# A change to a kernel

A Trainium2 kernel in Tile. Each change is traced through the code before it is run; then its result is given, and at the end why.

## The reference

~~~python
import numpy as np
import jax
import jax.numpy as jnp
def _softmax(x, axis=-1):
    return jax.nn.softmax(x, axis=axis)
def _gelu(x):
    return jax.nn.gelu(x, approximate=True)
def _silu(x):
    return jax.nn.silu(x)
def _sigmoid(x):
    return jax.nn.sigmoid(x)
def _layernorm(x, axis=-1, eps=1e-05):
    m = jnp.mean(x, axis=axis, keepdims=True)
    v = jnp.var(x, axis=axis, keepdims=True)
    return (x - m) / jnp.sqrt(v + eps)
def _scatter_add(tgt, idx, src, axis=0):
    return tgt.at[idx].add(src)
def _segment_sum(src, seg, n):
    return jax.ops.segment_sum(src, seg, n)
kernel_name = 'mk_seq_postln_d1_jaxref_r4_0c7530'
def setup_inputs(seed: int=0):
    np.random.seed(seed)
    _w = jnp.asarray
    def _L0_attn_setup():
        import jax, jax.numpy as jnp
        import numpy as np
        B, T, D = (1, 1024, 256)
        H, KD, VD = (16, 64, 64)
        MIN_THETA, MAX_THETA = (1.0, 10000.0)
        def _sin_cos(t, d, dtype):
            half = d // 2
            p = jnp.arange(half, dtype=dtype) / (half - 1)
            thetas = MIN_THETA * (MAX_THETA / MIN_THETA) ** p
            pos = jnp.arange(t, dtype=dtype)[:, None] / thetas[None, :]
            return (jnp.sin(pos), jnp.cos(pos))
        def _rope(x, sin, cos):
            d = x.shape[-1] // 2
            x_hi, x_lo = (x[..., :d], x[..., d:])
            y_lo = x_lo * cos + x_hi * sin
            y_hi = x_hi * cos - x_lo * sin
            return jnp.concatenate([y_lo, y_hi], axis=-1)
        key = jax.random.key(seed)
        k0, k1, k2 = jax.random.split(key, 3)
        x = jax.random.normal(k0, (B, T, D), dtype=jnp.float32)
        W_in = jax.random.normal(k1, ((2 * KD + VD) * H, D), dtype=jnp.float32) * 0.02
        b_in = jnp.zeros(((2 * KD + VD) * H,), dtype=jnp.float32)
        W_out = jax.random.normal(k2, (D, H * VD), dtype=jnp.float32) * 0.02
        b_out = jnp.zeros((D,), dtype=jnp.float32)
        return {'x': x, 'W_in': W_in, 'b_in': b_in, 'W_out': W_out, 'b_out': b_out}
    _L0_attn_in = _L0_attn_setup()
    def _L0_ffn_setup():
        import jax, jax.numpy as jnp
        import numpy as np
        N_EXPERTS = 16
        TOP_K = int(N_EXPERTS * 0.2)
        EPS = 1e-12
        key = jax.random.key(seed)
        ks = jax.random.split(key, 6)
        B, T, D, H, E = (4, 256, 256, 512, N_EXPERTS)
        x = jax.random.normal(ks[0], (B, T, D), dtype=jnp.float32)
        gate = jax.random.normal(ks[1], (D, E), dtype=jnp.float32)
        W1 = jax.random.normal(ks[2], (E, D, H), dtype=jnp.float32) * (1.0 / np.sqrt(D))
        b1 = jax.random.normal(ks[3], (E, H), dtype=jnp.float32) * 0.02
        W2 = jax.random.normal(ks[4], (E, H, D), dtype=jnp.float32) * (1.0 / np.sqrt(H))
        b2 = jax.random.normal(ks[5], (E, D), dtype=jnp.float32) * 0.02
        return {'x': x, 'gate': gate, 'W1': W1, 'b1': b1, 'W2': W2, 'b2': b2}
    _L0_ffn_in = _L0_ffn_setup()
    _d = {'L0_attn_x': _L0_attn_in['x'], 'L0_attn_W_in': _L0_attn_in['W_in'], 'L0_attn_b_in': _L0_attn_in['b_in'], 'L0_attn_W_out': _L0_attn_in['W_out'], 'L0_attn_b_out': _L0_attn_in['b_out'], 'L0_ffn_gate': _L0_ffn_in['gate'], 'L0_ffn_W1': _L0_ffn_in['W1'], 'L0_ffn_b1': _L0_ffn_in['b1'], 'L0_ffn_W2': _L0_ffn_in['W2'], 'L0_ffn_b2': _L0_ffn_in['b2']}
    _x0 = _d['L0_attn_x']
    _d['L0_attn_x'] = jax.random.normal(jax.random.fold_in(jax.random.key(seed), 1), (4, 1024, 256), dtype=_x0.dtype)
    del _x0
    return _d
def reference(L0_attn_x, L0_attn_W_in, L0_attn_b_in, L0_attn_W_out, L0_attn_b_out, L0_ffn_gate, L0_ffn_W1, L0_ffn_b1, L0_ffn_W2, L0_ffn_b2):
    def _L0_attn_ref(x, W_in, b_in, W_out, b_out):
        import jax, jax.numpy as jnp
        import numpy as np
        B, T, D = (1, 1024, 256)
        H, KD, VD = (16, 64, 64)
        MIN_THETA, MAX_THETA = (1.0, 10000.0)
        def _sin_cos(t, d, dtype):
            half = d // 2
            p = jnp.arange(half, dtype=dtype) / (half - 1)
            thetas = MIN_THETA * (MAX_THETA / MIN_THETA) ** p
            pos = jnp.arange(t, dtype=dtype)[:, None] / thetas[None, :]
            return (jnp.sin(pos), jnp.cos(pos))
        def _rope(x, sin, cos):
            d = x.shape[-1] // 2
            x_hi, x_lo = (x[..., :d], x[..., d:])
            y_lo = x_lo * cos + x_hi * sin
            y_hi = x_hi * cos - x_lo * sin
            return jnp.concatenate([y_lo, y_hi], axis=-1)
        b, t, _ = x.shape
        proj = x @ W_in.T + b_in
        i1, i2 = (KD * H, 2 * KD * H)
        q = proj[..., :i1].reshape(b, t, H, KD).transpose(0, 2, 1, 3)
        k = proj[..., i1:i2].reshape(b, t, H, KD).transpose(0, 2, 1, 3)
        v = proj[..., i2:].reshape(b, t, H, VD).transpose(0, 2, 1, 3)
        sin, cos = _sin_cos(t, KD, x.dtype)
        q = _rope(q, sin, cos)
        k = _rope(k, sin, cos)
        scale = 1.0 / np.sqrt(KD)
        att = jnp.einsum('bhqd,bhkd->bhqk', q, k) * jnp.asarray(scale, x.dtype)
        mask = jnp.tril(jnp.ones((t, t), dtype=bool))
        att = jnp.where(mask[None, None], att, jnp.asarray(-jnp.inf, x.dtype))
        att = jax.nn.softmax(att, axis=-1)
        y = jnp.einsum('bhqk,bhkd->bhqd', att, v)
        y = y.transpose(0, 2, 1, 3).reshape(b, t, H * VD)
        return y @ W_out.T + b_out
    def _L0_ffn_ref(x, gate, W1, b1, W2, b2):
        import jax, jax.numpy as jnp
        import numpy as np
        N_EXPERTS = 16
        TOP_K = int(N_EXPERTS * 0.2)
        EPS = 1e-12
        raw_gate = jax.nn.softmax(jnp.einsum('btd,de->bte', x, gate), axis=-1)
        _, topk_idx = jax.lax.top_k(raw_gate, TOP_K)
        mask = jax.nn.one_hot(topk_idx, raw_gate.shape[-1], dtype=raw_gate.dtype).sum(axis=2)
        gate_topk = mask * raw_gate
        gate_topk = gate_topk / jnp.maximum(jnp.sum(jnp.abs(gate_topk), axis=-1, keepdims=True), EPS)
        hidden = jax.nn.relu(jnp.einsum('btd,edh->bteh', x, W1) + b1)
        expert_out = jnp.einsum('bteh,ehd->bted', hidden, W2) + b2
        return jnp.einsum('bte,bted->btd', gate_topk, expert_out)
    x = L0_attn_x
    x = _layernorm(x + _L0_attn_ref(x, L0_attn_W_in, L0_attn_b_in, L0_attn_W_out, L0_attn_b_out), axis=-1)
    x = _layernorm(x + _L0_ffn_ref(x, L0_ffn_gate, L0_ffn_W1, L0_ffn_b1, L0_ffn_W2, L0_ffn_b2), axis=-1)
    return x
_drawn_inputs = setup_inputs
def setup_inputs(seed=0):
    import zlib
    import numpy as np
    out = dict(_drawn_inputs(seed))
    spreads = {'L0_attn_b_in': (0.0, 0.1), 'L0_attn_b_out': (0.0, 0.1)}
    factors = {'L0_ffn_b1': 5.124, 'L0_ffn_b2': 3.541}
    for name, (base, spread) in spreads.items():
        noise = np.random.default_rng([zlib.crc32(name.encode()), seed]).standard_normal(out[name].shape)
        drawn = base * np.exp(spread * noise) if base else spread * noise
        out[name] = jnp.asarray(drawn.astype(out[name].dtype))
    for name, factor in factors.items():
        out[name] = (out[name] * factor).astype(out[name].dtype)
    return out
~~~

## The kernel

This version passes the check below. Parts that the changes do not touch are left out, as marked.

~~~python
from contextlib import ExitStack
import numpy as np
import concourse.bass as bass
import concourse.tile as tile
from concourse import mybir
from concourse._compat import with_exitstack
from concourse.bass import ds, ts
from concourse.masks import make_causal_mask, make_identity
FP = mybir.dt.float32
I32 = mybir.dt.int32
AF = mybir.ActivationFunctionType
ALU = mybir.AluOpType
AX = mybir.AxisListType
PSUM = bass.MemoryType.PSUM
NO_SYNC = mybir.DependencyInfo(mybir.DependencyClass.NoSync, mybir.DependencyReason.DATA)
P = 128
B, T, D = 4, 1024, 256
H, KD = 16, 64
NP = H // 2
HF = H * KD
DC = D // P
TC = T // P
NG = T // 512
NT = B * T
E, TOPK, FF = 16, 3, 512
FC = FF // P
NTC = NT // P
NTB = NT // 512
LN_EPS = 1e-5
GATE_EPS = 1e-12
BIG = 1e30
S_BITS = 8
# ... lines 33 to 39 stand in the diff
NHUSUAL = E // 2
NUSUAL = NL1 + NL2 + NHUSUAL
W2_AT = DC * FF
B1_AT = W2_AT + FC * D
B2_AT = B1_AT + FC
WROW = B2_AT + D
SCALE = -0.125
def layernorm(nc, pool, acc, c0, n, eps_t):
# ... lines 48 to 54 stand in the diff
    nc.scalar.activation(std, mv[:, :, 1], AF.Sqrt, bias=eps_t)
    rstd = pool.tile([P, n], FP, tag=f"ln_rstd{n}")
# ... lines 57 to 67 stand in the diff
    with ExitStack() as ctx:
        def pool(name, bufs, **kw):
            return ctx.enter_context(tc.tile_pool(name=name, bufs=bufs, **kw))
        xp = pool("a_x", 3)
        wp = pool("a_w", 2)
        rp = pool("a_rope", 1)
# ... lines 74 to 82 left out
        ps_s = pool("ps_s", 4, space=PSUM)
        ps_y = pool("ps_y", 4, space=PSUM)
        xT_v = xT.rearrange("b (c p) t -> b p c t", p=P)
        x_v = x.rearrange("b (c p) d -> b p c d", p=P)
        late = tc.keep_in_program_order
        xts, accs = {}, {}
        def load_x(b, g):
# ... lines 90 to 97 stand in the diff
            return nc.sync.dma_start(out=wqk[n], in_=w_qk[n % NP])
        def load_v(n):
            wv[n] = wp.tile([P, DC, 2 * P], FP, tag="wv", name="wv")
            return nc.sync.dma_start(out=wv[n], in_=w_v[n % NP // 2])
        def load_o(n):
            wo[n] = wop.tile([P, D], FP, tag="wo", name="wo")
            return nc.sync.dma_start(out=wo[n], in_=w_outT[ts(n % NP, P)])
# ... lines 105 to 119 left out
        bo = cp.tile([P, D], FP, tag="bo")
        def load_rest():
            late(nc.sync.dma_start(out=bv, in_=b_v))
            late(nc.sync.dma_start(out=bo, in_=b_out.partition_broadcast(P)))
# ... lines 124 to 144 stand in the diff
                in_=zero.unsqueeze(1).to_broadcast([P, T * D // (P * 512), 512]),
            ))
        rot = {}
        raws, swps = {}, {}
        def project(n, i, g, kind=None):
            b, p = divmod(n, NP)
            if i == 0:
                half = rot[n, 0, g] = qkp.tile([P, 512], FP, tag=f"rotq{g}", name="rotq")
                part = raw = qkp.tile([P, 512], FP, tag="rawq", name="rawq")
                whole = True
            else:
                whole = (n, 1) in rot
# ... lines 157 to 160 left out
                part = raw[:, ts(g, 512)]
            ps = ps_s.tile([P, 512], FP, tag="s", name="pp")
# ... lines 163 to 205 left out
                vds[n // 2] = v_d.tile([NG, 2, 32, 2, 4, 2 * P], FP, tag="v_d", name="v_d")
# ... lines 207 to 263 left out
        order = {}
        def after(i, kind):
            tc.add_manual_dep(i.ins, order[kind].ins.name, NO_SYNC, reason="issue order")
# ... lines 267 to 277 left out
        def turn(n, i, hh, h, kind):
            if n not in turned:
                turned[n] = (
                    tp.tile([P, 2, 4, 29, 32], FP, tag="first", name="t_first"),
                    tp.tile([P, 2, 4, 13, 32], FP, tag="last", name="t_last"),
                )
            n_j = min(4, i + 1 - 4 * h)
            order["turn"] = router.on_dve = after(nc.vector.transpose(
                turned[n][h][:, hh, :, ds(i - 4 * h, n_j, step=7 - 4 * h), :],
                probs[n, i, hh][:, ds(512 * h, n_j * P)].rearrange("p (j u q) -> p u j q", u=4, q=32),
            ), kind)
        st = {}
# ... lines 290 to 307 left out
        def close(n):
# ... lines 309 to 315 left out
            st[n] = yT.rearrange("p i a q -> p (i a q)")
        def out(n, h):
            ps = ps_s.tile([P, 2, D], FP, tag="s", name="oo")
            for v in range(2):
                nc.tensor.matmul(
# ... lines 321 to 327 stand in the diff
        for i, g in ((1, 0), (1, 1), (0, 1), (0, 0)):
            project(0, i, g)
        rotate(0, 1)
        rotate(0, 0, 1)
# ... lines 332 to 338 stand in the diff
        with tc.manual_schedule(engines={mybir.EngineType.PE}):
            for n in range(n_pairs + 2):
                b, p = divmod(n, NP)
                if n == 2:
                    load_router()
# ... lines 344 to 349 stand in the diff
                        ends = scores(n, chunks[k])
                    m, kk = divmod(n * n_slots + k - 2, n_slots)
                    rows = [(qc, h) for h in (1, 0) for qc in chunks[kk] if qc >= 4 * h]
                    def turns(last):
                        qc, h = rows.pop(0)
                        for hh in range(2 if one_of(m) else 0):
                            turn(m, qc, hh, h, last)
                            last = "turn"
                        return last
                    if k == 2:
                        last = turns(last)
                    if k in (2, 5) and ahead:
                        project(n + 1, 0, int(k == 2), last)
                        last = "part"
# ... lines 364 to 402 left out
                        values(m, 2 * (n % 2) + k - 3)
                    if k in (1, 2) and n == 0:
                        values(0, k - 1)
# ... lines 406 to 415 stand in the diff
                            b - 1, accs[b - 1], ps_s, "s", ps_s, "s"
                        )
# ... lines 418 to 444 stand in the diff
        nc = self.nc
        def const(name, shape, pool=self.kp):
            a = self.given[name]
            t = pool.tile(shape, FP, tag=name, name=name)
# ... lines 449 to 459 stand in the diff
        self.gate_sb = self.kp.tile([P, DC, E], FP, tag="gate", name="gate_sb")
        late(nc.sync.dma_start(
            out=self.gate_sb, in_=self.given["gate"].rearrange("(c p) e -> p c e", p=P)
        ))
        c["ones"] = self.kp.tile([P, P], FP, tag="ones", name="ones")
        nc.vector.memset(c["ones"], 1.0)
        c["base_blk"] = self.kp.tile([P, E], FP, tag="base_blk", name="base_blk")
        nc.vector.tensor_scalar_mul(c["base_blk"], c["base"], 1.0 / S)
        self.at = self.kp.tile([P, E], FP, tag="at", name="at")
# ... lines 469 to 482 stand in the diff
        lg = rp.tile(full, FP, tag="lg", name="lg")
        st = {}
        def bc(t):
            return t.unsqueeze(2).to_broadcast(full)
        def turn(tb):
            t = rp.tile([P, DC, 512], FP, tag="x2T", name="x2T")
            for c in range(DC):
                ps = ps_t.tile([P, 512], FP, tag=t_tag, name="x2_ps")
                for u in range(4):
                    nc.tensor.transpose(ps[:, ts(u, P)], acc[:, tb * 4 + u, ts(c, P)], self.ident)
                if c % 2:
                    nc.vector.tensor_copy(t[:, c, :], ps)
                else:
                    nc.scalar.copy(t[:, c, :], ps)
            st["x2T"] = t
        def logits(tb):
            ps = ps_p.tile([P, 4, E], FP, tag=p_tag, name="lg_ps")
# ... lines 500 to 508 left out
        def choose():
# ... lines 510 to 518 left out
            gr = rp.tile([P, TOPK, TC], FP, tag="gr", name="gr")
            tmp = rp.tile(full, FP, tag="tmp", name="tmp")
            picks = rp.tile(full, FP, tag="picks", name="picks")
            hots = []
            rank_b = self.consts["rank"].unsqueeze(1).to_broadcast(full)
            for r in range(TOPK):
                hot = rp.tile(full, FP, tag=f"hot{r}", name=f"hot{r}")
# ... lines 526 to 533 stand in the diff
                    nc.vector.tensor_tensor(picks, picks, hot, ALU.add)
                if r < TOPK - 1:
                    nc.vector.scalar_tensor_tensor(lg, hot, -3e38, lg, ALU.mult, ALU.add)
                nc.vector.tensor_tensor(tmp, hot, pr, ALU.mult)
                nc.vector.tensor_reduce(gr[:, r, :], tmp, AX.X, ALU.add)
                hots.append(hot)
            nc.vector.tensor_tensor(s, gr[:, 0, :], gr[:, 1, :], ALU.add)
# ... lines 541 to 555 stand in the diff
                nc.tensor.matmul(
                    ps[:, i, :, :], lhsT=self.consts[k], rhs=st["picks"], start=True, stop=True
                )
            tot = rp.tile([P, E, TC], FP, tag="tot", name="tot")
            nc.vector.tensor_copy(tot, ps[:, 1, :, :].rearrange("p c e -> p e c"))
            slot = rp.tile(full, FP, tag="slot", name="slot")
            nc.vector.tensor_copy(slot, ps[:, 0, :, :])
# ... lines 563 to 573 left out
            nc.vector.tensor_tensor(self.at, upto[:, :, TC - 1], shift, ALU.add)
            nc.vector.tensor_tensor(slot, slot, tot.rearrange("p e c -> p c e"), ALU.add)
            slots = rp.tile([P, TOPK, TC], I32, tag="slots", name="slots")
            for r in range(TOPK):
                nc.vector.tensor_tensor(st["tmp"], st["hots"][r], slot, ALU.mult)
                nc.vector.tensor_reduce(st["m"], st["tmp"], AX.X, ALU.add)
                nc.vector.tensor_copy(slots[:, r, :], st["m"])
# ... lines 581 to 600 stand in the diff
        return cnt
    def blocks(self, cnt, tag, bits=S_BITS):
        nc = self.nc
        i = self.rp.tile([P, E], I32, tag="int", name="int")
# ... lines 605 to 612 left out
    def upto(self, n, tag):
        nc, g = self.nc, n.shape[1]
        incl = self.kp.tile([P, g], FP, tag=tag + "i", name=tag + "i")
        nc.vector.tensor_tensor_scan(incl, n, self.zeros[:, :g], 0.0, ALU.add, ALU.add)
        excl = self.kp.tile([P, g], FP, tag=tag + "e", name=tag + "e")
        nc.vector.tensor_tensor(excl, incl, n, ALU.subtract)
        return incl, excl
# ... lines 620 to 626 stand in the diff
        nc.vector.tensor_tensor(rise[:, : g - 1], step[:, 1:], step[:, : g - 1], ALU.subtract)
# ... lines 628 to 655 stand in the diff
        nc.vector.tensor_scalar_min(et, et, float(g - 1))
        if g > E:
            over = rp.tile([P, NL2], FP, tag="over", name="over")[:, :n_tiles]
            nc.vector.tensor_scalar(over, et, float(E), -float(E), ALU.is_ge, ALU.mult)
# ... lines 660 to 681 stand in the diff
        self.nc.vector.tensor_scalar_max(out, out, 0.0)
        self.nc.vector.tensor_tensor(out, out, n, ALU.min)
        return out
    def first_list(self):
        full = self.blocks(self.count(), "full")
        incl, excl = self.upto(full, "f")
        out = self.tiles(0, NL1, self.consts["base_blk"], incl, excl, S)
        self.done = self.taken(excl, full, NL1, "done")
        return out
    def second_lists(self):
        nc, kp = self.nc, self.kp
        cnt = self.count()
        nc.vector.tensor_scalar_add(cnt, cnt, float(P - 1))
        n = kp.tile([P, 2 * E], FP, tag="items", name="items")
        start = kp.tile([P, 2 * E], FP, tag="start", name="start")
        whole, odd = n[:, :E], n[:, E:]
        half = self.blocks(cnt, "rest", S_BITS - 1)
        pairs = self.blocks(cnt, "pairs")
        nc.vector.scalar_tensor_tensor(odd, pairs, -2.0, half, ALU.mult, ALU.add)
        nc.vector.tensor_tensor(whole, pairs, self.done, ALU.subtract)
        nc.vector.tensor_tensor(start[:, :E], self.consts["base_blk"], self.done, ALU.add)
        nc.vector.tensor_tensor(start[:, E:], self.consts["base_blk"], pairs, ALU.add)
        incl, excl = self.upto(n, "r")
        wide = self.tiles(1, NL2, start, incl, excl, S)
        done = self.taken(excl, n, NL2, "gone")
        nc.vector.tensor_tensor(start, start, done, ALU.add)
        nc.vector.tensor_scalar_mul(start, start, float(SH))
        nc.vector.tensor_tensor(n, n, done, ALU.subtract)
        nc.vector.tensor_scalar_mul(whole, whole, float(SH))
        incl, excl = self.upto(n, "s")
# ... lines 712 to 725 stand in the diff
        yp = pool("m_y", 8)
        op = pool("m_out", NTC // 4)
# ... lines 728 to 731 left out
        ps_r = pool("ps_r", 1, space=PSUM)
        wall_v = wall.rearrange("(e p) r -> e p r", p=P)
        st = {}
        lists = [first, None, None]
        order = [(0, i) for i in range(NL1)]
# ... lines 737 to 741 left out
        def of(t):
            k, i = order[t]
            return lists[k], i
        def halves(t):
            return 1 if order[t][0] == 2 else SH
        def sums_of(t):
# ... lines 748 to 770 stand in the diff
                for h in range(nh):
# ... lines 772 to 780 stand in the diff
            for f0 in range(0, FC, per):
                ps = ps_h.tile([P, per, n], FP, tag="h")
                for f in range(f0, f0 + per):
                    for c in range(DC):
                        nc.tensor.matmul(
                            ps[:, f - f0, :], lhsT=w[:, ds(c * FF + f * P, P)], rhs=xg[:, c, :n],
                            start=(c == 0), stop=(c == DC - 1),
                        )
                for f in range(f0, f0 + per):
                    nc.scalar.activation(
                        hid[:, f, :n], ps[:, f - f0, :], AF.Relu, bias=w[:, ds(B1_AT + f, 1)]
# ... lines 792 to 799 stand in the diff
                for f in range(FC):
                    nc.tensor.matmul(
                        ps[:, h, :], lhsT=hid[:, f, ts(h, P)], rhs=w[:, ds(W2_AT + f * D, D)],
                        start=(f == 0), stop=(f == FC - 1),
                    )
            y = yp.tile([P, SH, D], FP, tag="y")
            nc.vector.tensor_tensor(
                y[:, :nh], ps[:, :nh],
                w[:, ds(B2_AT, D)].unsqueeze(1).to_broadcast([P, nh, D]), ALU.add,
            )
# ... lines 810 to 820 stand in the diff
                    tc.declare_no_dep(
# ... lines 822 to 842 stand in the diff
        res = [op.tile([P, 4, D], FP, tag="r", name="res") for _ in range(n_k)]
        def first_sums():
            for k, r in enumerate(res):
# ... lines 846 to 863 stand in the diff
                        expert_out(t - 1)
                    hidden(t)
                    for go in side.get(t, []):
                        go()
                    if t0 < t < t1 - 1:
# ... lines 869 to 876 left out
        def statistics(k):
# ... lines 878 to 881 left out
            stats = sp.tile([P, 4, 6], FP, tag="o_stats", name="o_stats")
# ... lines 883 to 891 left out
        def scale(k):
            r, rstd, mv = res[k], rstds[k], mvs[k]
# ... lines 894 to 902 left out
        with tc.manual_schedule(engines={mybir.EngineType.DVE, mybir.EngineType.Activation}):
# ... lines 904 to 906 left out
                    scale(k - 1)
            scale(n_k - 1)
# ... lines 909 to 915 stand in the diff
    ap_ = ctx.enter_context(tc.tile_pool(name="acc", bufs=2))
    ident = cp.tile([P, P], FP, tag="ident")
    make_identity(nc, ident)
    eps_t = cp.tile([P, 1], FP, tag="eps")
    nc.vector.memset(eps_t, LN_EPS)
# ... lines 921 to 941 stand in the diff
    thetas = np.float32(1.0) * np.float32(10000.0) ** p
    pos = np.arange(T, dtype=np.float32)[:, None] / thetas[None, :]
    sin, cos = np.sin(pos).T, np.cos(pos).T
    return (
        np.ascontiguousarray(np.concatenate([cos] * 4), dtype=np.float32),
        np.ascontiguousarray(np.concatenate([sin, -sin] * 2), dtype=np.float32),
    )
def expert_rows(w1, b1, w2, b2):
    rows = [
# ... lines 951 to 955 left out
    return np.concatenate(rows, axis=2).reshape(E * P, WROW)
def kernel(**inputs):
# ... lines 958 to 963 left out
    given = {
# ... lines 965 to 968 left out
        "b_qk": b_in[: 2 * HF].reshape(2, NP, P).transpose(2, 0, 1),
        "b_v": b_in[2 * HF :].reshape(NP, P).T,
        "w_outT": i["L0_attn_W_out"].T,
        "b_out": i["L0_attn_b_out"],
        "cos": cos_t,
        "sin": sin_t,
# ... lines 975 to 984 stand in the diff
    nc = bacc.Bacc("TRN2", target_bir_lowering=False, num_devices=1)
    arrays, args = {}, []
    for name, a in given.items():
        a = np.ascontiguousarray(a)
        arrays[f"in_{name}_dram"] = a
        args.append(
            nc.dram_tensor(f"in_{name}_dram", a.shape, mybir.dt.from_np(a.dtype), kind="ExternalInput").ap()
        )
    args.append(nc.dram_tensor("out_0_dram", (B, T, D), FP, kind="ExternalOutput").ap())
# ... lines 994 to 997 left out
~~~

## The check

Each version is built for the chip and then run in the instruction-level simulator with its race detector on. The run must end, and the outputs must be finite and agree with the reference within bounds. A version can fail by a data race, a semaphore race, a deadlock, NaN or inf, wrong values, a read of memory that it has not written, or a refusal by the build. The simulator fills memory that was never written with NaN and refuses most reads of bytes that still belong to an earlier tile. Tile gives a tile its slot at its first write; tiles of one tag take their slots in the order in which the code first writes them, while other ready work may be reordered; a deadlock over slots is found when the kernel is built. The race detector takes semaphore waits and drains, with what follows from them, as order. Queue order serves between TensorE's matmuls and transposes, except in the row-tile case below; on another engine it does not order a compute instruction's write after an earlier compute instruction's read, whatever the distance. It also counts as data races, when nothing orders them, two engines on one PSUM bank and 32-partition quadrant, reads included; two matmuls from different row tiles of one tiling mode into one bank and quadrant; and two Pool instructions in which different Q7 cores both read or both write the same 16 partitions, the cores being counted from each operand's start partition. A wait on an engine's compute instruction covers its earlier compute instructions. Most reads of SBUF or PSUM bytes last written under another tensor's name are refused, padding included.

## Change 1, to the kernel above

~~~diff
--- before.py
+++ after.py
@@ -33,7 +33,9 @@
 S = 1 << S_BITS
 SH = S // P
 REG = NT // S
-NBLK = E * REG + 1
+NBLK = E * (REG + 1) + 1
+DX = D + 8
+ID, GT, RK = D, D + 2, D + 5
 NL1 = -(-(TOPK * (NT - T) - E * (S - 1)) // S)
 NL2 = TOPK * NT // S - NL1
 NHALF = (TOPK * NT + E * (P - 1)) // P - TOPK * NT // P
@@ -48,7 +50,7 @@
     stats = pool.tile([P, n, 6], FP, tag=f"ln_stats{n}")
     mv = pool.tile([P, n, 2], FP, tag=f"ln_mv{n}")
     for i in range(n):
-        nc.vector.bn_stats(stats[:, i, :], acc[:, c0 + i, :])
+        nc.vector.bn_stats(stats[:, i, :], acc[:, c0 + i, :D])
     for i in range(n):
         nc.vector.bn_aggr(mv[:, i, :], stats[:, i, :])
     std = pool.tile([P, n], FP, tag=f"ln_std{n}")
@@ -57,11 +59,11 @@
     nc.vector.reciprocal(rstd, std)
     for i in range(n):
         nc.vector.tensor_scalar(
-            acc[:, c0 + i, :], acc[:, c0 + i, :], mv[:, i, 0:1], rstd[:, i : i + 1],
+            acc[:, c0 + i, :D], acc[:, c0 + i, :D], mv[:, i, 0:1], rstd[:, i : i + 1],
             ALU.subtract, ALU.mult,
         )
 def attention(
-    tc, ap_, ident, eps_t, zero, router, x_a, x_b, sums, v_d,
+    tc, ap_, ident, eps_t, zero, router, sums, v_d,
     x, xT, w_qk, w_v, b_qk, b_v, w_outT, b_out, cos_t, sin_t,
 ):
     nc = tc.nc
@@ -90,8 +92,8 @@
             xts[b, g] = xp.tile([P, DC, 512], FP, tag="xT", name="xT")
             return nc.sync.dma_start(out=xts[b, g], in_=xT_v[b, :, :, ts(g, 512)])
         def load_acc(b):
-            accs[b] = ap_.tile([P, TC, D], FP, tag="acc", name="acc")
-            late(nc.sync.dma_start(out=accs[b], in_=x_v[b]))
+            accs[b] = ap_.tile([P, TC, DX], FP, tag="acc", name="acc")
+            late(nc.sync.dma_start(out=accs[b][:, :, :D], in_=x_v[b]))
         wqk, wv, wo = {}, {}, {}
         def load_qk(n):
             wqk[n] = wp.tile([P, DC, 2, P], FP, tag="wqk", name="wqk")
@@ -124,21 +126,21 @@
             load_acc(0)
         def load_router():
             router.start(late)
-            for d in (x_b, *sums):
+            for d in sums:
                 late(nc.sync.dma_start(
                     out=d[NT:].rearrange("(p h) d -> p (h d)", p=P), in_=zero
                 ))
         def residual(b, h):
-            a = accs[b][:, ts(h, TC // 2), :]
+            a = accs[b][:, ts(h, TC // 2), :D]
             after(nc.gpsimd.tensor_tensor(
                 a, a, bo.unsqueeze(1).to_broadcast([P, TC // 2, D]), ALU.add,
             ), "divide")
         def normalise(b, small):
             layernorm(nc, small, accs[b], 0, TC, eps_t)
-            for d in ([x_a] if b < B - 1 else []) + [x_b, sums[0]]:
-                nc.sync.dma_start(
-                    out=d[ds(b * T, T)].rearrange("(c p) d -> p c d", p=P), in_=accs[b]
-                )
+            nc.sync.dma_start(
+                out=sums[0][ds(b * T, T)].rearrange("(c p) d -> p c d", p=P),
+                in_=accs[b][:, :, :D],
+            )
             late(nc.sync.dma_start(
                 out=sums[1][ds(b * T, T)].rearrange("(p c) d -> p (c d)", p=P)
                 .rearrange("p (k n) -> p k n", n=512),
@@ -321,7 +323,7 @@
                     ps[:, v, :], lhsT=st[n][:, ts(2 * h + v, P)], rhs=wo[n],
                     start=True, stop=True,
                 )
-            return accs[n // NP][:, ds(2 * h, 2), :], ps
+            return accs[n // NP][:, ds(2 * h, 2), :D], ps
         chunks = [(7,), (6,), (5,), (4,), (3, 2), (1, 0)]
         n_slots = len(chunks)
         n_pairs = B * NP
@@ -332,7 +334,7 @@
         for cc in (2, 3):
             values(0, cc)
         load_rest()
-        plan = {}
+        plan, ahead_plan = {}, {}
         first = []
         def one_of(n):
             return 0 <= n < n_pairs
@@ -344,6 +346,8 @@
                 for k in range(n_slots):
                     here, before, ahead = (one_of(n + i) for i in (0, -1, 1))
                     part, ends, last = None, [], "scores"
+                    for go in ahead_plan.pop((n, k), []):
+                        go()
                     if k == 2 and before:
                         product(n - 1, 1)
                     if here:
@@ -406,10 +410,12 @@
                     if k in (0, 4):
                         if n < 2 and k == 4 * (1 - n):
                             residual(0, n)
-                        if p == NP - 1 and b + 1 < B:
-                            residual(b + 1, k // 4)
+                        if p == 0 and 0 < b < B:
+                            residual(b, k // 4)
                     for go in plan.pop((n, k), []):
                         go()
+                    if k == 2 and p == NP - 1 and b + 1 < B:
+                        load_acc(b + 1)
                     if k == 1 and p == 1 and 0 < b < B:
                         normalise(b - 1, sp)
                         steps, place, scatters = router.batch(
@@ -418,27 +424,26 @@
                         for i, go in enumerate(steps):
                             plan[n + i // 2, (3, 5, 1, 3)[i]] = [go]
                         plan[n + 2, 3] = [place]
-                        for i in range(3):
-                            for slot, c0, c1 in ((0, 0, 2), (1, 2, 4), (5, 4, 8)):
-                                plan[n + 3 + i, slot] = scatters[8 * i + c0 : 8 * i + c1]
+                        at = [(n + 2 + i, i2, 1) for i, i2 in ((0, 4), (0, 5))]
+                        at += [(n + 3 + i // 6, i % 6, 1) for i in range(18)]
+                        at += [(n + 3 + i // 2, 2 * (i % 2), 0) for i in range(4)]
+                        for (m, slot, end), go in zip(sorted(at), scatters):
+                            (plan if end else ahead_plan).setdefault((m, slot), []).append(go)
                         if b == B - 1:
-                            plan[n + 6, 1] = [lambda: first.extend(router.first_list())]
-                            plan[n + 6, 3] = [
-                                lambda: first[1](router.on_dve), lambda: first[2](ps_s, "s")
-                            ]
+                            plan.setdefault((n + 6, 1), []).append(
+                                lambda: first.extend(router.first_list())
+                            )
                 if b + 1 < B:
-                    if p == 3:
-                        load_acc(b + 1)
                     if p == 4:
                         late(load_x(b + 1, 0))
                     if p == 6:
                         late(load_x(b + 1, 1))
-            assert not plan
-        return first[0], accs[B - 1], lambda small: normalise(B - 1, small)
+            assert not plan and not ahead_plan
+        return first, accs[B - 1], lambda small: normalise(B - 1, small)
 class Router:
-    def __init__(self, tc, ctx, ident, given, table):
+    def __init__(self, tc, ctx, ident, given, xs):
         self.tc, self.nc = tc, tc.nc
-        self.ident, self.given, self.table = ident, given, table
+        self.ident, self.given, self.xs = ident, given, xs
         self.kp = ctx.enter_context(tc.tile_pool(name="r_keep", bufs=1))
         self.rp = ctx.enter_context(tc.tile_pool(name="r_tmp", bufs=1))
     def start(self, late):
@@ -449,11 +454,9 @@
             late(nc.sync.dma_start(out=t, in_=a.partition_broadcast(P) if len(a.shape) == 1 else a))
             return t
         c = self.consts = {
-            "dump": const("dump", [P, S], self.rp),
             "rank": const("rank", [P, E]),
             "base": const("base", [P, E]),
             "tile": const("tile", [P, NL2]),
-            "part": const("part", [P, 1]),
             "tok": const("tok", [P, NTC]),
             "tri": const("tri", [P, P]),
         }
@@ -469,14 +472,7 @@
         nc.vector.tensor_copy(self.at, c["base"])
         self.zeros = self.kp.tile([P, E * TC], FP, tag="zeros", name="zeros")
         nc.vector.memset(self.zeros, 0.0)
-        rows = self.rp.tile([P, S, 2], FP, tag="rows", name="blank")
-        nc.vector.memset(rows[:, :, 1], 0.0)
-        nc.vector.tensor_copy(rows[:, :, 0], c["dump"])
-        flat = rows.rearrange("p q j -> p (q j)")
-        blocks = self.table.rearrange("(k q) j -> k (q j)", q=S)
-        for k in range(0, NBLK, P):
-            n = min(P, NBLK - k)
-            late(nc.sync.dma_start(out=blocks[k : k + n], in_=flat[:n]))
+        late(nc.sync.dma_start(out=self.xs[(NBLK - 1) * S :], in_=self.given["pad"]))
     def batch(self, b, acc, ps_t, t_tag, ps_p, p_tag):
         nc, rp, kp, tc = self.nc, self.rp, self.kp, self.tc
         full = [P, TC, E]
@@ -526,8 +522,9 @@
                 nc.vector.tensor_reduce(m, lg, AX.X, ALU.max)
                 nc.vector.tensor_tensor(hot, lg, bc(m), ALU.is_equal)
                 nc.vector.tensor_tensor(hot, hot, rank_b, ALU.mult)
-                nc.vector.tensor_reduce(m, hot, AX.X, ALU.max)
-                nc.vector.tensor_tensor(hot, rank_b, bc(m), ALU.is_equal)
+                best = acc[:, :, RK + r]
+                nc.vector.tensor_reduce(best, hot, AX.X, ALU.max)
+                nc.vector.tensor_tensor(hot, rank_b, bc(best), ALU.is_equal)
                 if r == 0:
                     nc.vector.tensor_copy(picks, hot)
                 else:
@@ -541,15 +538,15 @@
             nc.vector.tensor_tensor(s, s, gr[:, 2, :], ALU.add)
             nc.vector.tensor_scalar_max(s, s, GATE_EPS)
             nc.vector.reciprocal(s, s)
-            pair = rp.tile([P, TOPK, TC, 2], FP, tag="pair", name="pair", bufs=2)
             nc.vector.tensor_tensor(
-                pair[:, :, :, 1], gr, s.unsqueeze(1).to_broadcast([P, TOPK, TC]), ALU.mult
+                acc[:, :, GT : GT + TOPK].rearrange("p c r -> p r c"), gr,
+                s.unsqueeze(1).to_broadcast([P, TOPK, TC]), ALU.mult,
             )
             nc.vector.tensor_copy(
-                pair[:, :, :, 0],
-                self.consts["tok"][:, ts(b, TC)].unsqueeze(1).to_broadcast([P, TOPK, TC]),
-            )
-            st.update(m=m, tmp=tmp, picks=picks, hots=hots, pair=pair)
+                acc[:, :, ID:GT],
+                self.consts["tok"][:, ts(b, TC)].unsqueeze(2).to_broadcast([P, TC, GT - ID]),
+            )
+            st.update(m=m, tmp=tmp, picks=picks, hots=hots)
         def place():
             ps = ps_p.tile([P, 2, TC, E], FP, tag=p_tag, name="cnt_ps")
             for i, k in enumerate(("tri", "ones")):
@@ -581,20 +578,22 @@
             st["slots"] = slots
         def scatter(c, r):
             i = nc.gpsimd.indirect_dma_start(
-                out=self.table,
+                out=self.xs,
                 out_offset=bass.IndirectOffsetOnAxis(ap=st["slots"][:, r, c : c + 1], axis=0),
-                in_=st["pair"][:, r, c, :], in_offset=None,
-            )
-            tc.declare_no_dep(
-                i.ins, group=f"scatter{b}", reason="the entries of two scatters differ"
-            )
-            tc.add_to_no_dep_group(f"scatter{b}", i.ins)
+                in_=acc[:, c, :], in_offset=None,
+            )
+            self.apart(i, f"scatter{b}", "two tokens of an expert have two rows")
             tc.add_manual_dep(
                 i.ins, self.behind.ins.name, NO_SYNC, reason="issue order"
             )
+            if b == B - 1:
+                self.behind = i
         return [
             lambda: turn(0), lambda: logits(0), lambda: turn(1), lambda: logits(1),
         ], place, [lambda c=c, r=r: scatter(c, r) for c in range(TC) for r in range(TOPK)]
+    def apart(self, i, group, reason):
+        self.tc.declare_no_dep(i.ins, group=group, reason=reason)
+        self.tc.add_to_no_dep_group(group, i.ins)
     def count(self):
         cnt = self.rp.tile([P, E], FP, tag="cnt", name="cnt")
         self.nc.vector.tensor_tensor(cnt, self.at, self.consts["base"], ALU.subtract)
@@ -620,7 +619,7 @@
     def tiles(self, k, n_tiles, start, incl, excl, q):
         nc, rp, kp = self.nc, self.rp, self.kp
         g, n_blk = start.shape[1], NBLK * S // q
-        qh = q // P
+        full = [P, n_tiles, g]
         step = rp.tile([P, 2 * E], FP, tag="step", name="step")[:, :g]
         nc.vector.tensor_tensor(step, start, excl, ALU.subtract)
         rise = rp.tile([P, 2 * E], FP, tag="rise", name="rise")[:, :g]
@@ -628,28 +627,11 @@
         nc.vector.tensor_scalar(
             rise[:, g - 1 :], step[:, g - 1 :], -1.0, 4.0 * n_blk, ALU.mult, ALU.add
         )
-        past = rp.tile([P, 2 * E], FP, tag="past", name="past")[:, :g]
-        nc.vector.tensor_scalar(past, incl, self.consts["part"], 1.0, ALU.is_le, ALU.mult)
-        nc.vector.tensor_tensor(past, past, rise, ALU.mult)
-        blk = rp.tile([P, 1], FP, tag="blk", name="blk")
-        nc.vector.tensor_reduce(blk, past, AX.X, ALU.add)
-        nc.vector.tensor_tensor(blk, blk, step[:, 0:1], ALU.add)
-        nc.vector.tensor_tensor(blk, blk, self.consts["part"], ALU.add)
-        nc.vector.tensor_scalar_min(blk, blk, float((NBLK - 1) * S // q))
-        idx = rp.tile([P, 1], I32, tag="idx", name="idx")
-        nc.vector.tensor_copy(idx, blk)
-        np_ = -(-n_tiles // 32) * 32
-        rows = rp.tile([P, q, 2], FP, tag=f"rows{q}" if q < S else "rows", name="rows")
-        i = nc.gpsimd.indirect_dma_start(
-            out=rows[:np_].rearrange("p q j -> p (q j)"), out_offset=None,
-            in_=self.table.rearrange("(k q) j -> k (q j)", q=q),
-            in_offset=bass.IndirectOffsetOnAxis(ap=idx[:np_], axis=0),
-        )
-        self.tc.add_manual_dep(i.ins, self.behind.ins.name, NO_SYNC, reason="issue order")
+        tile_n = self.consts["tile"][:, :n_tiles]
         le = rp.tile([P, NL2, 2 * E], FP, tag="le", name="le")[:, :n_tiles, :g]
         nc.vector.tensor_tensor(
-            le, incl.unsqueeze(1).to_broadcast([P, n_tiles, g]),
-            self.consts["tile"][:, :n_tiles].unsqueeze(2).to_broadcast([P, n_tiles, g]), ALU.is_le,
+            le, incl.unsqueeze(1).to_broadcast(full), tile_n.unsqueeze(2).to_broadcast(full),
+            ALU.is_le,
         )
         et = rp.tile([P, NL2], FP, tag="et", name="et")[:, :n_tiles]
         nc.vector.tensor_reduce(et, le, AX.X, ALU.add)
@@ -660,22 +642,24 @@
             nc.vector.tensor_tensor(et, et, over, ALU.add)
         expert = kp.tile([P, n_tiles], I32, tag=f"expert{k}", name=f"expert{k}")
         nc.vector.tensor_copy(expert, et)
-        plain = rp.tile([P, 2, S], FP, tag="plain", name="plain")[:, :, :q]
-        ids = kp.tile([P, qh, n_tiles], I32, tag=f"ids{k}", name=f"ids{k}")
-        gates = kp.tile([P, qh, n_tiles], FP, tag=f"gates{k}", name=f"gates{k}")
-        def part(behind):
-            i = nc.vector.tensor_copy(plain[:np_], rows[:np_].rearrange("p q j -> p j q"))
-            self.tc.add_manual_dep(i.ins, behind.ins.name, NO_SYNC, reason="issue order")
-        def turn(ps_pool, tag):
-            ps = ps_pool.tile([P, 2, qh, np_], FP, tag=tag, name="ids_ps")
-            for j in range(2):
-                for h in range(qh):
-                    nc.tensor.transpose(
-                        ps[:, j, h, :], plain[:np_, j, ts(h, P)], self.ident[:np_, :np_]
-                    )
-            nc.vector.tensor_copy(ids, ps[:, 0, :, :n_tiles])
-            nc.vector.tensor_copy(gates, ps[:, 1, :, :n_tiles])
-        return (expert, ids, gates), part, turn
+        rank = kp.tile([P, n_tiles], FP, tag=f"rank{k}", name=f"rank{k}")
+        nc.vector.tensor_scalar(rank, et, -1.0, float(E), ALU.mult, ALU.add)
+        nc.vector.tensor_tensor(le, le, rise.unsqueeze(1).to_broadcast(full), ALU.mult)
+        blk = rp.tile([P, NL2], FP, tag="blk", name="blk")[:, :n_tiles]
+        nc.vector.tensor_reduce(blk, le, AX.X, ALU.add)
+        nc.vector.scalar_tensor_tensor(blk, blk, step[:, 0:1], tile_n, ALU.add, ALU.add)
+        nc.vector.tensor_scalar_min(blk, blk, float(n_blk - 1))
+        block = kp.tile([P, n_tiles], I32, tag=f"block{k}", name=f"block{k}")
+        nc.vector.tensor_copy(block, blk)
+        return expert, block, rank
+    def ends(self):
+        i = self.kp.tile([P, E], I32, tag="ends", name="ends")
+        self.nc.vector.tensor_copy(i, self.at)
+        def pad(e):
+            v = self.nc.sync.value_load(i[0:1, e : e + 1], min_val=0, max_val=(NBLK - 2) * S)
+            d = self.nc.sync.dma_start(out=self.xs[ds(v, S)], in_=self.given["pad"])
+            self.apart(d, f"scatter{B - 1}", "the rows behind an expert's last")
+        return [lambda e=e: pad(e) for e in range(E)]
     def taken(self, excl, n, limit, tag):
         out = self.kp.tile([P, n.shape[1]], FP, tag=tag, name=tag)
         self.nc.vector.tensor_scalar(out, excl, -1.0, float(limit), ALU.mult, ALU.add)
@@ -712,14 +696,15 @@
         self.used = kp.tile([P, 1], I32, tag="used", name="used")
         nc.vector.tensor_copy(self.used, incl[:, 2 * E - 1 :])
         return wide, self.tiles(2, NHALF, start, incl, excl, P)
-def moe(tc, router, first, last_norm, acc, ident, eps_t, wall, x_a, x_b, sums, out):
+def moe(tc, router, first, last_norm, acc, ident, eps_t, wall, xs, sums, out):
     nc = tc.nc
     with ExitStack() as ctx:
         def pool(name, bufs, **kw):
             return ctx.enter_context(
                 tc.tile_pool(name=name, bufs=bufs, reuse_waits="tile", **kw)
             )
-        xp = pool("m_x", 8)
+        xp = pool("m_x", 7)
+        gp = pool("m_g", 8)
         wp = pool("m_w", 5)
         xgp = pool("m_xg", 2)
         hp = pool("m_h", 2)
@@ -748,23 +733,31 @@
             return sums[1 if NUSUAL - 6 <= t < NUSUAL else t % 2]
         def behind(i):
             tc.add_manual_dep(i.ins, router.behind.ins.name, NO_SYNC, reason="issue order")
+            router.behind = i
             return i
+        rows_v = {
+            1: xs.rearrange("(k p) d -> k p d", p=P),
+            SH: xs.rearrange("(k p h) d -> k p (h d)", p=P, h=SH),
+        }
         def load(t):
-            (expert, _, _), i = of(t)
+            (expert, block, _), i = of(t)
+            nh = halves(t)
+            x = xp.tile([P, SH, DX], FP, tag="x", name="x")
+            k = nc.sync.value_load(
+                block[0:1, i : i + 1], min_val=0, max_val=NBLK * SH // nh - 1
+            )
+            d = nc.sync.dma_start(
+                out=x[:, :nh].rearrange("p h d -> p (h d)"),
+                in_=rows_v[nh][ds(k, 1)].rearrange("o p r -> (o p) r"),
+            )
+            if t < NL1:
+                router.apart(d, f"scatter{B - 1}", "whole blocks of the earlier batches")
             w = wp.tile([P, WROW], FP, tag="w", name="w")
             e = nc.sync.value_load(expert[0:1, i : i + 1], min_val=0, max_val=E - 1)
             nc.sync.dma_start(out=w, in_=wall_v[ds(e, 1)].rearrange("o p r -> (o p) r"))
-            st[t] += [w]
-        def gather(t):
-            (_, ids, _), i = of(t)
-            x = xp.tile([P, SH, D], FP, tag="x", name="x")
-            for h in range(halves(t)):
-                router.behind = behind(nc.gpsimd.indirect_dma_start(
-                    out=x[:, h, :], out_offset=None, in_=x_a if t < NL1 else x_b,
-                    in_offset=bass.IndirectOffsetOnAxis(ap=ids[:, h, i : i + 1], axis=0),
-                ))
-            st[t] = [x]
+            st[t] = [x, w]
         def turn(t):
+            (_, _, rank), i = of(t)
             x, nh = st[t][0], halves(t)
             ps = ps_t.tile([P, DC, S], FP, tag="t")
             for c in range(DC):
@@ -772,9 +765,21 @@
                     nc.tensor.transpose(ps[:, c, ts(h, P)], x[:, h, ts(c, P)], ident)
             xg = xgp.tile([P, DC, S], FP, tag="xg")
             nc.vector.tensor_copy(xg[:, :, : nh * P], ps[:, :, : nh * P])
-            st[t].append(xg)
+            ids = gp.tile([P, SH], I32, tag="ids", name="ids")
+            nc.vector.tensor_copy(ids[:, :nh], x[:, :nh, ID])
+            mine = gp.tile([P, SH, TOPK], FP, tag="mine", name="mine")
+            nc.vector.tensor_scalar(
+                mine[:, :nh], x[:, :nh, RK : RK + TOPK], rank[:, i : i + 1], 1.0,
+                ALU.is_equal, ALU.mult,
+            )
+            nc.vector.tensor_tensor(
+                mine[:, :nh], mine[:, :nh], x[:, :nh, GT : GT + TOPK], ALU.mult
+            )
+            gates = gp.tile([P, SH], FP, tag="gates", name="gates")
+            nc.vector.tensor_reduce(gates[:, :nh], mine[:, :nh], AX.X, ALU.add)
+            st[t] += [xg, ids, gates]
         def hidden(t):
-            _, w, xg = st[t]
+            _, w, xg, _, _ = st[t]
             n = halves(t) * P
             hid = hp.tile([P, FC, S], FP, tag="hid")
             per = 512 // n
@@ -792,8 +797,7 @@
                     )
             st[t].append(hid)
         def expert_out(t):
-            _, w, _, hid = st.pop(t)
-            (_, ids, gates), i = of(t)
+            _, w, _, ids, gates, hid = st.pop(t)
             nh = halves(t)
             ps = ps_o.tile([P, SH, D], FP, tag="o")
             for h in range(nh):
@@ -810,11 +814,11 @@
             before = None
             for h in range(nh):
                 router.on_dve = nc.vector.tensor_scalar(
-                    y[:, h, :], y[:, h, :], gates[:, h, i : i + 1], 1.0, ALU.mult, ALU.mult
+                    y[:, h, :], y[:, h, :], gates[:, h : h + 1], 1.0, ALU.mult, ALU.mult
                 )
             for h in range(nh):
                 s = behind(nc.gpsimd.indirect_dma_start(
-                    out=sums_of(t), out_offset=bass.IndirectOffsetOnAxis(ap=ids[:, h, i : i + 1], axis=0),
+                    out=sums_of(t), out_offset=bass.IndirectOffsetOnAxis(ap=ids[:, h : h + 1], axis=0),
                     in_=y[:, h, :], in_offset=None, compute_op=ALU.add,
                 ))
                 if before is not None:
@@ -822,21 +826,23 @@
                         s.ins, before.ins, reason="an expert has a token once: other rows"
                     )
                 before = s
+                if spread_rows and t >= 5:
+                    spread_rows.pop(0)()
         steps, place, scatters = router.batch(B - 1, acc, ps_t, "t", ps_r, "r")
         side = {1: steps[:1], 2: steps[1:3], 3: steps[3:], 5: [place]}
-        for i, go in enumerate(scatters):
-            side.setdefault(6 + i // 8, []).append(go)
-        later = []
+        spread_rows = scatters
+        def row():
+            spread_rows.pop(0)()
         def second():
-            for k, (tiles, *go) in enumerate(router.second_lists()):
-                lists[1 + k] = tiles
-                later.append(go)
-        def begun():
-            for part, go in later:
-                part(router.on_dve)
-                go(ps_r, "r")
-        side[9] = [second]
-        side[14] = [begun]
+            lists[1:] = router.second_lists()
+        for t in range(6, 14):
+            side[t] = [row]
+        side[9].append(second)
+        ends = []
+        for t in range(8, 16):
+            side.setdefault(t, []).append(
+                lambda: [ends.pop(0)() for _ in range(2)] if ends or ends.extend(router.ends()) is None else 0
+            )
         sums_v = [s[:NT].rearrange("(p c) d -> p c d", p=P) for s in sums]
         out_v = out.rearrange("b t d -> (b t) d").rearrange("(p c) d -> p c d", p=P)
         n_k = NTC // 4
@@ -846,18 +852,14 @@
                 nc.sync.dma_start(out=r, in_=sums_v[0][:, ts(k, 4), :])
         side[NUSUAL - 4] = [first_sums]
         def run(t0, t1, begun=lambda: None):
-            with tc.manual_schedule(engines={mybir.EngineType.PE}):
-                for t in range(t0, t0 + 6):
-                    gather(t)
-                    if t < t0 + 4:
-                        load(t)
+            with tc.manual_schedule(engines={mybir.EngineType.PE, mybir.EngineType.SP}):
+                for t in range(t0, t0 + 4):
+                    load(t)
                 begun()
                 turn(t0)
                 for t in range(t0, t1):
                     if t + 4 < t1:
                         load(t + 4)
-                    if t + 6 < t1:
-                        gather(t + 6)
                     if t + 1 < t1:
                         turn(t + 1)
                     if t == t1 - 1:
@@ -909,7 +911,7 @@
 @with_exitstack
 def block_kernel(
     ctx, tc, x, xT, w_qk, w_v, b_qk, b_v, w_outT, b_out, cos_t, sin_t, gate, wall, rank_t, base_t,
-    tile_t, dump_t, part_t, tok_t, tri_t, out,
+    tile_t, pad_t, tok_t, tri_t, out,
 ):
     nc = tc.nc
     cp = ctx.enter_context(tc.tile_pool(name="const", bufs=1))
@@ -921,21 +923,19 @@
     zero = cp.tile([P, 512], FP, tag="zero")
     nc.gpsimd.memset(zero, 0.0)
     dp = ctx.enter_context(tc.tile_pool(name="dram", bufs=1, space=bass.MemoryType.DRAM))
-    x_a = dp.tile([NT - T, D], FP, tag="x_a", name="x_a")
-    x_b = dp.tile([NT + S, D], FP, tag="x_b", name="x_b")
     sums = [dp.tile([NT + S, D], FP, tag=f"sums{i}", name=f"sums{i}") for i in range(2)]
-    table = dp.tile([NBLK * S, 2], FP, tag="table", name="table")
+    xs = dp.tile([NBLK * S, DX], FP, tag="xs", name="xs")
     v_d = ctx.enter_context(tc.tile_pool(name="v_dram", bufs=2, space=bass.MemoryType.DRAM))
     given = {
-        "gate": gate, "rank": rank_t, "base": base_t, "tile": tile_t, "dump": dump_t,
-        "part": part_t, "tok": tok_t, "tri": tri_t,
+        "gate": gate, "rank": rank_t, "base": base_t, "tile": tile_t, "pad": pad_t,
+        "tok": tok_t, "tri": tri_t,
     }
-    router = Router(tc, ctx, ident, given, table)
+    router = Router(tc, ctx, ident, given, xs)
     first, acc, last_norm = attention(
-        tc, ap_, ident, eps_t, zero, router, x_a, x_b, sums, v_d,
+        tc, ap_, ident, eps_t, zero, router, sums, v_d,
         x, xT, w_qk, w_v, b_qk, b_v, w_outT, b_out, cos_t, sin_t,
     )
-    moe(tc, router, first, last_norm, acc, ident, eps_t, wall, x_a, x_b, sums, out)
+    moe(tc, router, first, last_norm, acc, ident, eps_t, wall, xs, sums, out)
 def rope_tables():
     half = KD // 2
     p = np.arange(half, dtype=np.float32) / np.float32(half - 1)
@@ -975,10 +975,12 @@
         "gate": i["L0_ffn_gate"],
         "wall": expert_rows(i["L0_ffn_W1"], i["L0_ffn_b1"], i["L0_ffn_W2"], i["L0_ffn_b2"]),
         "rank": np.arange(E, 0, -1, dtype=np.float32),
-        "base": (np.arange(E) * REG * S).astype(np.float32),
+        "base": (np.arange(E) * (REG + 1) * S).astype(np.float32),
         "tile": np.arange(NL2, dtype=np.float32),
-        "dump": (NT + np.arange(S)).astype(np.float32),
-        "part": np.arange(P, dtype=np.float32)[:, None],
+        "pad": np.pad(
+            np.repeat((NT + np.arange(S, dtype=np.float32))[:, None], GT - ID, axis=1),
+            ((0, 0), (ID, DX - GT)),
+        ),
         "tok": np.arange(NT, dtype=np.float32).reshape(NTC, P).T,
         "tri": np.triu(np.ones((P, P), np.float32), 1),
     }
~~~

### Trace

1. Inventory, in diff order.
 - Constants: `NBLK` = 16·17+1 = 273, `DX` = 264, ID 256, GT 258, RK 261.
 - `layernorm`, `load_acc`, `residual`, `normalise` and `out` use `:D` of a 264-wide acc; the `x_a` and `x_b` writes go.
 - `plan` gains `ahead_plan`, scatters are respaced, `load_acc(b + 1)` moves to p=7, k=2, and residual moves to p=0.
 - `Router`: table, dump and part give way to `xs` and `pad`. `choose` writes acc columns 256..263, and `scatter` sends whole acc rows.
 - `tiles` returns expert, block and rank; `ends` is new.
 - `moe`: `load` reads `xs` on SP, and `turn` makes ids and gates. SP joins the manual schedule, the last batch's scatters are spread, and `begun` for the lists goes.
 - Host: base, pad.

2. Is each scattered row fully written? `acc[:, c, :]` is 264 columns. The load fills 0..255, `acc[:, :, ID:GT]` fills 256..257, GT..GT+2 = 258..260, and `best = acc[:, :, RK + r]` for r=0..2 fills 261..263. Nothing is left as NaN. The pad array is 256 + 2 + 6 = 264 columns, with ids NT+row in the two ID columns and zeros elsewhere.

3. `xs` extents. It has 273·256 = 69888 rows. Expert e starts at e·4352. A count of at most 4096 leaves 256 spare rows for its pad. The last expert's greatest end is 65280+4096 = 69376, which is 271·256, the bound `(NBLK - 2) * S`. Writing 256 more ends at 69632, before the dummy block at 69632..69887 written by `start`. The extents fit.

4. Are unwritten rows read? Second-list blocks reach the count rounded up to 128, at most 127 rows past the end; `pad(e)` writes 256. Dummy tiles: `rise` at g-1 telescopes to 4·n_blk + tile, and `tensor_scalar_min(blk, blk, float(n_blk - 1))` gives 272 (q=256) or 545 (q=128), both in the pad block. First-list tiles are full blocks: NL1 = ceil((9216-4080)/256) = 21, a guaranteed lower bound. `value_load` maxima are 272 and 545, which agree. Every row read has a writer.

5. Tile decoding. For live tile i of expert e, le sums to e, the rises give step[e], and step[0] is included, so blk = start[e]-excl[e]+i. With g=32 the `over` term brings et back to 0..15 before `rank` is taken. rank = 16-et matches the host's 16..1. `le` is multiplied in place only after the `et` reduce. Pad ranks of 0 never equal a rank in 1..16, so their gates are zero.

6. Duplicate indices in a scatter? The Trainium skill's DMA page requires unique indices within one DMA. For SH=2, row = 256k+2p+h; real ids belong to one expert, and the ids of one pad run are distinct offsets. The `before` no-dep pair covers both halves of one tile, whose ids also differ. The dummy block gives NT+2p+h, again distinct. This holds.

7. Schedule in attention. For b, n=8b+1. Steps sit at (n,3), (n,5), (n+1,1), (n+1,3), and place at (n+2,3). Scatter positions number 2+18+4 = 24 = TC·TOPK. The first is (n+2,4), after place; the last is (n+5,5), which is p=6. The `setdefault` appends never overwrite a step. For b=3, n=25 and the scatters end at pair 30; `first_list` is at (31,1). Both plans empty before the assert.

8. acc slots, bufs=2. accs[b+1] takes the slot of accs[b-1], first written at pair 8b+7, k=2. The last scatter from accs[b-1] is traced at pair 8b+6, so every reader precedes the load. residual(b) at p=0 follows the load; b=4 is excluded by `0 < b < B`. No slot cycle appears.

9. Spread in moe. `place` is side[5]. At t=6..13, `row` pops one and `expert_out(t-1)`, traced after the side list for middle t, pops two. That is 8·3 = 24. At t=13 three remain: `row` takes one and expert_out(12) takes two. No pop hits an empty list. Pads: t=8..15, two each = 16, and the first call extends `ends`. `second` runs at 9. load(21), the first second-list load, is traced at t=17, after scatters (13) and pads (15).

10. Does `apart` remove a needed order? Loads with t<21 skip group scatter3 only. They read full blocks below the counts of the first three batches, while last-batch scatters and pads write at or beyond those counts. The addresses are disjoint. Loads 0..3 precede the last-batch scatters in the code, so their dependency on earlier batches stands, and later loads follow on the same SP stream. Load 21 and later declare nothing, so they depend on scatters and pads. How the group history records interleaved readers, scatters and pads of differing extents is not printed; the table's use shows only the scatter part.

11. Can SP in program order hang? load(t+4) needs w(t-1)'s slot (5 bufs), freed by `expert_out(t-1)`. That needs PE work on tiles already loaded and nothing later on SP. x has 7 slots with about 5 live. At the start, SP holds loads 0..3 and then the DMAs of `normalise`, which wait on the layernorm; no SP work behind them feeds it. Pads wait on `self.at`, from place at t=5. `first_sums` at 52 waits on earlier sums[0] scatters. Load 21 waits on Pool scatters chained behind expert_out(12). No cycle is seen. `late` inside an SP manual schedule is a combination whose handling is not shown.

12. Pool order: `behind` and, for the last batch, `scatter` both advance `router.behind`, so the chain follows program order. The setting of `behind` during attention is in omitted lines.

13. Operand legality. ids come from fp32 to int32 copies of at most 4351, exact. `mine` takes a [P,1] fp32 scalar. `best` is a strided SBUF reduce output. The cross-queue DMAs are plain copies without cast, so SP is legal. Space: x goes from 8·2048 to 7·2112 bytes, acc grows by 512 in total, and dump, rows and plain go. `lists[1:]` becomes two triples, which `load` and `turn` unpack; the list `first` also unpacks to three.

14. Removed waits: the id-table reads and `x_a`/`x_b` gathers go along with their producers. sums[0] still receives the normalised x before the accumulates, as a tracked dependency.

15. Weighing: values, rows, counts and slots all close. The riskiest new access is a first-list load beside last-batch scatters and pads, closed by the full-block count of `first_list` and pads starting at `self.at`. Remaining doubt is the group tracking in step 10 and SP ordering in step 11. The forecast is a pass.

Verdict before the run: it passes the check (chance of passing: 75 in 100).

### Result

The version passed the check. It also gave the right result on a Trainium2 chip.

## Why change 1 passed

A near version produced NaN or inf:

~~~text
NonfiniteError: xs_74 has 12408 nan elements, 18.359375%
~~~

From that version to this one:

~~~diff
--- before.py
+++ after.py
@@ -657,6 +657,6 @@
         self.nc.vector.tensor_copy(i, self.at)
         def pad(e):
-            v = self.nc.sync.value_load(i[0:1, e : e + 1], min_val=0, max_val=(NBLK - 1) * S)
-            d = self.nc.sync.dma_start(out=self.xs[ds(v, P)], in_=self.given["pad"][:P])
+            v = self.nc.sync.value_load(i[0:1, e : e + 1], min_val=0, max_val=(NBLK - 2) * S)
+            d = self.nc.sync.dma_start(out=self.xs[ds(v, S)], in_=self.given["pad"])
             self.apart(d, f"scatter{B - 1}", "the rows behind an expert's last")
         return [lambda e=e: pad(e) for e in range(E)]
~~~

The weak place is the region behind an expert's last row. `whole, odd = n[:, :E], n[:, E:]` puts pairs and odd halves in one list, and `wide = self.tiles(1, NL2, start, incl, excl, S)` draws 27 tiles of 256 rows from it. An odd half can therefore be read as a whole 256-row block that holds only 1 to 128 real rows, leaving 128 to 255 rows behind the end. `self.xs[ds(v, S)]` with the full `pad` writes 256 rows from the end, so each of them is defined.

The near version wrote `ds(v, P)`, 128 rows. Its message fits exactly: 12408 elements at 18.359375 percent make 67584 = 256·264, one wide tile, and 12408/264 = 47 unwritten rows. So 81 real rows, 128 pad rows and 47 of NaN is the likely split.

The extra block in `NBLK = E * (REG + 1) + 1`, with the matching `base`, gives each expert 17 blocks. 4096 rows plus 256 of padding end at 4352, so no pad reaches the next expert. Pads are all traced by t=15. Load 21, the first of the second lists, is traced at t=17 without the `apart` exemption. That NaN marks unwritten memory is the simulator's stated rule.

The trace in hindsight. The forecast was right. Step 4 decided it, but by a false margin: "Second-list blocks reach the count rounded up to 128, at most 127 rows past the end". An odd half taken by the wide list is read as 256 rows, so up to 255 rows lie past the end. With 127 the near version's 128 pad rows would have sufficed, yet it left 47 rows unwritten. The conclusion holds through the 256 rows of `pad(e)`.

The other counts hold on recount: 69376, 69632, 24 scatters, 16 pads, first-list length 21. The result settles the doubts of steps 10, 11 and 12 for this build: the group's tracking, `late` beside SP in the manual schedule, and the omitted start of `behind`. Step 9 leaned on the order of `expert_out` in left-out lines.

To carry over. When rows are read by whole blocks straight from a scattered buffer, work out the longest block that any list can read past a group's end, leftovers taken by a wider list included, and check that the padding covers it without reaching the next group.
